# A change to a kernel

A Trainium2 kernel in Tile for eight cores. Each change is traced through the code before it is run; then its result is given, and at the end why.

## The reference

~~~python
import numpy as np
import jax
import jax.numpy as jnp
def _softmax(x, axis=-1):
    return jax.nn.softmax(x, axis=axis)
def _gelu(x):
    return jax.nn.gelu(x, approximate=True)
def _silu(x):
    return jax.nn.silu(x)
def _sigmoid(x):
    return jax.nn.sigmoid(x)
def _layernorm(x, axis=-1, eps=1e-05):
    m = jnp.mean(x, axis=axis, keepdims=True)
    v = jnp.var(x, axis=axis, keepdims=True)
    return (x - m) / jnp.sqrt(v + eps)
def _scatter_add(tgt, idx, src, axis=0):
    return tgt.at[idx].add(src)
def _segment_sum(src, seg, n):
    return jax.ops.segment_sum(src, seg, n)
kernel_name = 'mk_cond_seq_d1_seqx_r4_319652'
def setup_float32(seed: int=0):
    np.random.seed(seed)
    _w = jnp.asarray
    def _rec_inputs():
        import jax
        import jax.numpy as jnp
        _rk = jax.random.key(0)
        x = -0.0002928 + 1 * jax.random.normal(jax.random.fold_in(_rk, 1), (2, 1024, 256), jnp.float32)
        _lenS = 1024 - jax.random.randint(jax.random.fold_in(_rk, 7), (2,), 0, max(1, 1024 // 4) + 1, jnp.int32)
        _lenS2 = 1024 - jax.random.randint(jax.random.fold_in(_rk, 8), (2,), 0, max(1, 1024 // 4) + 1, jnp.int32)
        cond_1024 = 0.000887014 + 1.03683 * jax.random.normal(jax.random.fold_in(_rk, 11), (2, 256), jnp.float32)
        return (x, cond_1024)
    x, cond_1024 = _rec_inputs()
    def _L0_cond_setup():
        import math
        import jax, jax.numpy as jnp
        import numpy as np
        D_MODEL = 256
        N_HEADS = 16
        FFN_DIM = 1024
        EPS = 1e-05
        def _layernorm(x, w, b):
            mu = jnp.mean(x, axis=-1, keepdims=True)
            var = jnp.var(x, axis=-1, keepdims=True)
            return (x - mu) * jax.lax.rsqrt(var + EPS) * w + b
        def _modulate(x, shift, scale):
            return x * (1.0 + scale[:, None, :]) + shift[:, None, :]
        key = jax.random.key(0)
        ks = jax.random.split(key, 16)
        B, S, D, F = (2, 512, D_MODEL, FFN_DIM)
        s = 0.02
        return {'x': jax.random.normal(ks[0], (B, S, D), jnp.float32), 't_emb': jax.random.normal(ks[1], (B, D), jnp.float32), 'ln1_w': jnp.ones((D,), jnp.float32), 'ln1_b': jnp.zeros((D,), jnp.float32), 'ln2_w': jnp.ones((D,), jnp.float32), 'ln2_b': jnp.zeros((D,), jnp.float32), 'wq': jax.random.normal(ks[2], (D, D), jnp.float32) * s, 'bq': jnp.zeros((D,), jnp.float32), 'wk': jax.random.normal(ks[3], (D, D), jnp.float32) * s, 'bk': jnp.zeros((D,), jnp.float32), 'wv': jax.random.normal(ks[4], (D, D), jnp.float32) * s, 'bv': jnp.zeros((D,), jnp.float32), 'wo': jax.random.normal(ks[5], (D, D), jnp.float32) * s, 'bo': jnp.zeros((D,), jnp.float32), 'wt_attn': jax.random.normal(ks[6], (D, 2 * D), jnp.float32) * s, 'bt_attn': jnp.zeros((2 * D,), jnp.float32), 'wt_ffn': jax.random.normal(ks[7], (D, 2 * D), jnp.float32) * s, 'bt_ffn': jnp.zeros((2 * D,), jnp.float32), 'w1': jax.random.normal(ks[8], (D, F), jnp.float32) * s, 'b1': jnp.zeros((F,), jnp.float32), 'w2': jax.random.normal(ks[9], (F, D), jnp.float32) * s, 'b2': jnp.zeros((D,), jnp.float32)}
    _L0_cond_all = _L0_cond_setup()
    _L0_cond_in = {k: v for k, v in _L0_cond_all.items() if k in ('ln1_w', 'ln1_b', 'ln2_w', 'ln2_b', 'wq', 'bq', 'wk', 'bk', 'wv', 'bv', 'wo', 'bo', 'wt_attn', 'bt_attn', 'wt_ffn', 'bt_ffn', 'w1', 'b1', 'w2', 'b2')}
    del _L0_cond_all
    return {'x': x, 'cond_1024': cond_1024, 'L0_cond_ln1_w': _L0_cond_in['ln1_w'], 'L0_cond_ln1_b': _L0_cond_in['ln1_b'], 'L0_cond_ln2_w': _L0_cond_in['ln2_w'], 'L0_cond_ln2_b': _L0_cond_in['ln2_b'], 'L0_cond_wq': _L0_cond_in['wq'], 'L0_cond_bq': _L0_cond_in['bq'], 'L0_cond_wk': _L0_cond_in['wk'], 'L0_cond_bk': _L0_cond_in['bk'], 'L0_cond_wv': _L0_cond_in['wv'], 'L0_cond_bv': _L0_cond_in['bv'], 'L0_cond_wo': _L0_cond_in['wo'], 'L0_cond_bo': _L0_cond_in['bo'], 'L0_cond_wt_attn': _L0_cond_in['wt_attn'], 'L0_cond_bt_attn': _L0_cond_in['bt_attn'], 'L0_cond_wt_ffn': _L0_cond_in['wt_ffn'], 'L0_cond_bt_ffn': _L0_cond_in['bt_ffn'], 'L0_cond_w1': _L0_cond_in['w1'], 'L0_cond_b1': _L0_cond_in['b1'], 'L0_cond_w2': _L0_cond_in['w2'], 'L0_cond_b2': _L0_cond_in['b2']}
def reference_float32(x, cond_1024, L0_cond_ln1_w, L0_cond_ln1_b, L0_cond_ln2_w, L0_cond_ln2_b, L0_cond_wq, L0_cond_bq, L0_cond_wk, L0_cond_bk, L0_cond_wv, L0_cond_bv, L0_cond_wo, L0_cond_bo, L0_cond_wt_attn, L0_cond_bt_attn, L0_cond_wt_ffn, L0_cond_bt_ffn, L0_cond_w1, L0_cond_b1, L0_cond_w2, L0_cond_b2):
    import jax
    import jax.numpy as jnp
    def _L0_cond_ref(x, t_emb, ln1_w, ln1_b, ln2_w, ln2_b, wq, bq, wk, bk, wv, bv, wo, bo, wt_attn, bt_attn, wt_ffn, bt_ffn, w1, b1, w2, b2):
        import math
        import jax, jax.numpy as jnp
        import numpy as np
        D_MODEL = 256
        N_HEADS = 16
        FFN_DIM = 1024
        EPS = 1e-05
        def _layernorm(x, w, b):
            mu = jnp.mean(x, axis=-1, keepdims=True)
            var = jnp.var(x, axis=-1, keepdims=True)
            return (x - mu) * jax.lax.rsqrt(var + EPS) * w + b
        def _modulate(x, shift, scale):
            return x * (1.0 + scale[:, None, :]) + shift[:, None, :]
        B, S, D = x.shape
        H = N_HEADS
        hd = D // H
        residual = x
        xn = _layernorm(x, ln1_w, ln1_b)
        t_attn = t_emb @ wt_attn + bt_attn
        shift_a, scale_a = jnp.split(t_attn, 2, axis=-1)
        xn = _modulate(xn, shift_a, scale_a)
        q = (xn @ wq + bq).reshape(B, S, H, hd).transpose(0, 2, 1, 3)
        k = (xn @ wk + bk).reshape(B, S, H, hd).transpose(0, 2, 1, 3)
        v = (xn @ wv + bv).reshape(B, S, H, hd).transpose(0, 2, 1, 3)
        scores = jnp.einsum('bhqd,bhkd->bhqk', q, k) / math.sqrt(hd)
        attn = jax.nn.softmax(scores, axis=-1)
        out = jnp.einsum('bhqk,bhkd->bhqd', attn, v)
        out = out.transpose(0, 2, 1, 3).reshape(B, S, D)
        x = residual + (out @ wo + bo)
        residual = x
        xn = _layernorm(x, ln2_w, ln2_b)
        t_ffn = t_emb @ wt_ffn + bt_ffn
        shift_f, scale_f = jnp.split(t_ffn, 2, axis=-1)
        xn = _modulate(xn, shift_f, scale_f)
        h = jax.nn.gelu(xn @ w1 + b1, approximate=False)
        x = residual + (h @ w2 + b2)
        return x
    x = _L0_cond_ref(x, cond_1024, L0_cond_ln1_w, L0_cond_ln1_b, L0_cond_ln2_w, L0_cond_ln2_b, L0_cond_wq, L0_cond_bq, L0_cond_wk, L0_cond_bk, L0_cond_wv, L0_cond_bv, L0_cond_wo, L0_cond_bo, L0_cond_wt_attn, L0_cond_bt_attn, L0_cond_wt_ffn, L0_cond_bt_ffn, L0_cond_w1, L0_cond_b1, L0_cond_w2, L0_cond_b2)
    return x
_drawn_inputs = setup_float32
def setup_float32(seed=0):
    import zlib
    import numpy as np
    out = dict(_drawn_inputs(seed))
    spreads = {'L0_cond_ln1_w': (1.0, 0.6),
     'L0_cond_ln1_b': (0.0, 0.726),
     'L0_cond_ln2_w': (1.0, 0.6),
     'L0_cond_ln2_b': (0.0, 0.73),
     'L0_cond_bq': (0.0, 0.8),
     'L0_cond_bk': (0.0, 0.8),
     'L0_cond_bv': (0.0, 0.271),
     'L0_cond_bo': (0.0, 0.1),
     'L0_cond_bt_attn': (0.0, 0.748),
     'L0_cond_bt_ffn': (0.0, 0.482),
     'L0_cond_b1': (0.0, 0.1),
     'L0_cond_b2': (0.0, 0.1)}
    factors = {'L0_cond_wq': 8.0, 'L0_cond_wk': 8.0}
    for name, (base, spread) in spreads.items():
        noise = np.random.default_rng([zlib.crc32(name.encode()), seed]).standard_normal(out[name].shape)
        drawn = base * np.exp(spread * noise) if base else spread * noise
        out[name] = jnp.asarray(drawn.astype(out[name].dtype))
    for name, factor in factors.items():
        out[name] = (out[name] * factor).astype(out[name].dtype)
    return out
def setup_inputs():
    return {k: jnp.asarray(v).astype(jnp.bfloat16) for k, v in setup_float32(0).items()}
def reference(**inputs):
    out = reference_float32(**{k: v.astype(jnp.float32) for k, v in inputs.items()})
    return jax.tree.map(lambda v: v.astype(jnp.bfloat16), out)
~~~

## The kernel

This version passes the check below.

~~~python
from concourse import bass, mybir, masks
F32 = mybir.dt.float32
BF = mybir.dt.bfloat16
ALU = mybir.AluOpType
ACTF = mybir.ActivationFunctionType
AX = mybir.AxisListType
NG = 6
def input_shard_spec():
    return {
        "x": ("core_a", None, None),
        "cond_1024": ("core_a", None),
    }
def kernel(tc, ins, outs):
    nc = tc.nc
    L = {k[len("L0_cond_"):]: v for k, v in ins.items() if k.startswith("L0_cond_")}
    x, cond, out = ins["x"], ins["cond_1024"], outs[0]
    sp, act, pool, dve, pe = nc.sync, nc.scalar, nc.gpsimd, nc.vector, nc.tensor
    with (
        tc.sbuf_pool(name="const", bufs=1) as cp,
        tc.sbuf_pool(name="work", bufs=2) as wp,
        tc.sbuf_pool(name="pt", bufs=6) as ptp,
        tc.psum_pool(name="psS", bufs=3) as psS,
        tc.psum_pool(name="psT", bufs=3) as psT,
        tc.psum_pool(name="psO", bufs=1) as psO,
    ):
        def bank(p, name, dt=F32):
            return p.tile([128, 512 if dt == F32 else 1024], dt, name=name, tag="S" if p is psS else "T")
        xt = cp.tile([128, 4, 2, 256], BF, name="xt")
        for i in range(2):
            sp.dma_start(
                out=xt[:, 2 * i:2 * i + 2],
                in_=x[0, i * 512:(i + 1) * 512, :].rearrange("(b p t) d -> p b t d", b=2, t=2),
            )
        def cols(eng, ap, n, name):
            t = cp.tile([128, n], BF, name=name)
            eng.dma_start(out=t[:], in_=ap.rearrange("(c p) -> p c", p=128))
            return t
        def wload(eng, ap, kt, f, name):
            t = cp.tile([128, kt, f], BF, name=name)
            eng.dma_start(out=t[:], in_=ap.rearrange("(c p) f -> p c f", p=128))
            return t
        def bcast(eng, ap, name):
            t = cp.tile([128, 256], BF, name=name)
            eng.dma_start(out=t[:], in_=ap.rearrange("(o f) -> o f", o=1).broadcast_to([128, 256]))
            return t
        cT = cols(act, cond[0, :], 2, "cT")
        wta = wload(act, L["wt_attn"], 2, 512, "wta")
        wk = wload(sp, L["wk"], 2, 256, "wk")
        bta = cols(act, L["bt_attn"], 4, "bta")
        l1w = cols(act, L["ln1_w"], 2, "l1w")
        l1b = cols(sp, L["ln1_b"], 2, "l1b")
        wq = wload(sp, L["wq"], 2, 256, "wq")
        bqb = cp.tile([128, NG], BF, name="bqb")
        pool.memset(bqb[:], 0.0)
        for r in range(2):
            act.dma_start(out=bqb[64 * r:64 * r + 48, 0:5], in_=L["bq"][0:240].rearrange("(c p) -> p c", p=48))
            sp.dma_start(out=bqb[64 * r:64 * r + 16, 5:6], in_=L["bq"][240:256].rearrange("(c p) -> p c", p=16))
        wv = wload(sp, L["wv"], 2, 256, "wv")
        pid = sp.partition_id()
        qb = pid % 4
        xr = cp.tile([128, 2, 256], BF, name="xr")
        sp.dma_start(out=xr[:], in_=x[0, bass.ds(qb * 256, 256), :].rearrange("(p t) d -> p t d", t=2))
        wo = wload(sp, L["wo"], 2, 256, "wo")
        bvc = cols(sp, L["bv"], 2, "bvc")
        bo = bcast(sp, L["bo"], "bo")
        b2 = bcast(sp, L["b2"], "b2")
        wtf = wload(sp, L["wt_ffn"], 2, 512, "wtf")
        btf = cols(sp, L["bt_ffn"], 4, "btf")
        l2w = cols(sp, L["ln2_w"], 2, "l2w")
        l2b = cols(sp, L["ln2_b"], 2, "l2b")
        w1 = wload(sp, L["w1"], 2, 1024, "w1")
        b1r = cp.tile([128, 1024], BF, name="b1r")
        w2 = wload(sp, L["w2"], 8, 256, "w2")
        ident = cp.tile([128, 128], BF, name="ident")
        masks.make_identity(nc, ident[:])
        mhalf = cp.tile([128, 4], F32, name="mhalf")
        dve.memset(mhalf[:], -0.5)
        mask1 = cp.tile([128, 3], BF, name="mask1")
        dve.memset(mask1[:], 1.0)
        onecol = cp.tile([128, 1], F32, name="onecol")
        dve.memset(onecol[:], 1.0)
        for r in range(2):
            m = mask1[64 * r:64 * r + 64]
            pool.affine_select(out=m, in_=m, compare_op=ALU.is_ge, fill=0.0, base=0, pattern=[[-16, 3]],
                               channel_multiplier=1)
            pool.affine_select(out=m, in_=m, compare_op=ALU.is_ge, fill=0.0, base=15, pattern=[[16, 3]],
                               channel_multiplier=-1)
            o = onecol[64 * r:64 * r + 64]
            pool.affine_select(out=o, in_=o, compare_op=ALU.is_equal, fill=0.0, base=-48, pattern=[[0, 1]],
                               channel_multiplier=1)
        wkp = cp.tile([128, 2, NG, 64], BF, name="wkp")
        dve.memset(wkp[:], 0.0)
        act.copy(wkp[:, :, 0:5, 0:48], wk[:, :, 0:240].rearrange("p k (g c) -> p k g c", c=48))
        act.copy(wkp[:, :, 5, 0:16], wk[:, :, 240:256])
        wqp = cp.tile([128, 2, NG, 2, 64], BF, name="wqp")
        dve.memset(wqp[:], 0.0)
        for r in range(2):
            e = act.copy if r else pool.tensor_copy
            e(wqp[:, :, 0:5, r, 0:48], wq[:, :, 0:240].rearrange("p k (g c) -> p k g c", c=48))
            e(wqp[:, :, 5, r, 0:16], wq[:, :, 240:256])
        V = cp.tile([128, 8, 16, 17], BF, name="V")
        dve.memset(V[:, :, :, 16:17], 1.0)
        e0 = cp.tile([128, 128], BF, name="e0")
        dve.memset(e0[:], 0.0)
        dve.memset(e0[0:1, :], 1.0)
        dve.memset(b1r[:], 0.0)
        sp.dma_start(out=b1r[0:1, :], in_=L["b1"].rearrange("(o f) -> o f", o=1))
        bqf = cp.tile([128, NG], F32, name="bqf")
        pool.tensor_copy(bqf[:], bqb[:])
        KT = [cp.tile([128, 512], BF, name=f"KT{g}") for g in range(NG)]
        QM = [cp.tile([128, 256], BF, name=f"QM{h}") for h in range(16)]
        def condition(wt, bt, lw, lb, name):
            ps = bank(psT, "ps_c" + name)
            for c in range(4):
                for k in range(2):
                    pe.matmul(ps[:, c:c + 1], lhsT=wt[:, k, c * 128:(c + 1) * 128], rhs=cT[:, k:k + 1],
                              start=(k == 0), stop=(k == 1))
            t = cp.tile([128, 4], F32, name="t" + name)
            dve.tensor_tensor(t[:], ps[:, 0:4], bt[:], op=ALU.add)
            A = cp.tile([128, 2], F32, name="A" + name)
            C = cp.tile([128, 2], F32, name="C" + name)
            dve.scalar_tensor_tensor(A[:], in0=t[:, 2:4], scalar=1.0, in1=lw[:], op0=ALU.add, op1=ALU.mult)
            dve.scalar_tensor_tensor(C[:], in0=t[:, 2:4], scalar=1.0, in1=lb[:], op0=ALU.add, op1=ALU.mult)
            dve.tensor_tensor(C[:], C[:], t[:, 0:2], op=ALU.add)
            return A, C
        def stats(tiles, name):
            n = len(tiles)
            st = wp.tile([128, n, 6], F32, name="st" + name)
            mv = wp.tile([128, n, 2], F32, name="mv" + name)
            for t, s in enumerate(tiles):
                dve.bn_stats(st[:, t], s)
            for t in range(n):
                dve.bn_aggr(mv[:, t], st[:, t])
            ve = wp.tile([128, n], F32, name="ve" + name)
            rs = wp.tile([128, n], F32, name="rs" + name)
            dve.tensor_scalar(ve[:], mv[:, :, 1], 1e-5, None, op0=ALU.add)
            pool.tensor_tensor(rs[:], ve[:], mhalf[:, 0:n], op=ALU.pow)
            return mv, rs
        xnT = cp.tile([128, 2, 1024], BF, name="xnT")
        zt = cp.tile([128, 4, 2, 256], BF, name="zt")
        sts = []
        for i in range(2):
            tl = [xt[:, 2 * i + b, t] for b in range(2) for t in range(2)]
            sts.append((tl, stats(tl, f"x{i}")))
        A1, C1 = condition(wta, bta, l1w, l1b, "a")
        for i in range(2):
            tl, (mv, rs) = sts[i]
            nm = wp.tile([128, 4], F32, name=f"nm{i}")
            dve.scalar_tensor_tensor(nm[:], in0=mv[:, :, 0], scalar=-1.0, in1=rs[:], op0=ALU.mult, op1=ALU.mult)
            for j in range(4):
                b, t = j // 2, j % 2
                z = zt[:, 2 * i + b, t]
                if j < 3:
                    dve.tensor_scalar(z, tl[j], mv[:, j, 0:1], rs[:, j:j + 1], op0=ALU.subtract, op1=ALU.mult)
                else:
                    act.activation(z, tl[j], ACTF.Identity, scale=rs[:, j:j + 1], bias=nm[:, j:j + 1])
            for d in range(2):
                ps = bank(psS, "ps_t", BF)
                for j in range(4):
                    pe.transpose(ps[:, j * 128:(j + 1) * 128], zt[:, 2 * i + j // 2, j % 2, d * 128:(d + 1) * 128],
                                 ident[:])
                o = xnT[:, d, i * 512:(i + 1) * 512]
                if d == 0:
                    dve.tensor_scalar(o, ps[:, 0:512], A1[:, d:d + 1], C1[:, d:d + 1], op0=ALU.mult, op1=ALU.add)
                else:
                    act.activation(o, ps[:, 0:512], ACTF.Identity, scale=A1[:, d:d + 1], bias=C1[:, d:d + 1])
        pidp = pe.partition_id()
        qoff = (pidp % 4) * 256
        def emit_k(g):
            ps = bank(psT, "ps_k")
            for r in range(2):
                for k in range(2):
                    pe.matmul(ps[64 * r:64 * r + 64, :], lhsT=wkp[:, k, g, :], rhs=xnT[:, k, r * 512:(r + 1) * 512],
                              start=(k == 0), stop=(k == 1))
            act.activation(KT[g][:], ps[:], ACTF.Identity, bias=onecol[:])
        def emit_q(g, eng):
            ps = bank(psT, "ps_q")
            for k in range(2):
                pe.matmul(ps[:, 0:256], lhsT=wqp[:, k, g, :, :].rearrange("p r c -> p (r c)"),
                          rhs=xnT[:, k, bass.ds(qoff, 256)], start=(k == 0), stop=(k == 1))
            QT = wp.tile([128, 256], BF, name="QT", tag="QT")
            act.activation(QT[:], ps[:, 0:256], ACTF.Identity, bias=bqf[:, g:g + 1])
            for i in range(3 if g < 5 else 1):
                if eng is dve:
                    dve.tensor_scalar(QM[3 * g + i][:], QT[:], mask1f[:, i:i + 1], None, op0=ALU.mult)
                else:
                    pool.tensor_tensor(QM[3 * g + i][:], QT[:], mask1[:, i:i + 1].broadcast_to([128, 256]),
                                       op=ALU.mult)
        mask1f = cp.tile([128, 3], F32, name="mask1f")
        pool.tensor_copy(mask1f[:], mask1[:])
        def emit_v(k2, eng):
            ps = bank(psT, "ps_v")
            for kk in range(2):
                for k in range(2):
                    kt = 2 * k2 + kk
                    pe.matmul(ps[:, kk * 256:(kk + 1) * 256], lhsT=xnT[:, k, kt * 128:(kt + 1) * 128], rhs=wv[:, k, :],
                              start=(k == 0), stop=(k == 1))
            act.copy(V[:, 2 * k2:2 * k2 + 2, :, 0:16], ps[:].rearrange("p (t h d) -> p t h d", t=2, d=16))
        Mn = cp.tile([128, 32, 3], BF, name="Mn")
        def emit_max(u):
            qt, h = divmod(u, 16)
            g = h // 3
            for r in range(2):
                ps = bank(psS, "ps_s")
                pe.matmul(ps[:], lhsT=QM[h][64 * r:64 * r + 48, qt * 128:(qt + 1) * 128],
                          rhs=KT[g][64 * r:64 * r + 48, :], start=True, stop=True)
                dve.tensor_reduce(Mn[:, u, r:r + 1], ps[:], axis=AX.X, op=ALU.max, negate=True)
            pool.tensor_scalar(Mn[:, u, 2:3], Mn[:, u, 0:1], Mn[:, u, 1:2], None, op0=ALU.min)
            for r in range(2):
                sp.dma_start(out=QM[h][64 * r + 48:64 * r + 49, qt * 128:(qt + 1) * 128], in_=Mn[:, u, 2:3])
        def emit_soft(u, O):
            qt, h = divmod(u, 16)
            g = h // 3
            pts = []
            for r in range(2):
                ps = bank(psT, "ps_st")
                for kt in range(4):
                    pe.matmul(ps[:, kt * 128:(kt + 1) * 128], lhsT=KT[g][64 * r:64 * r + 49, kt * 128:(kt + 1) * 128],
                              rhs=QM[h][64 * r:64 * r + 49, qt * 128:(qt + 1) * 128], start=True, stop=True)
                PT = ptp.tile([128, 512], BF, name="PT")
                act.activation(PT[:], ps[:], ACTF.Exp, scale=0.25)
                pts.append(PT)
            for kt in range(8):
                for r in range(2):
                    pe.matmul(O[:, r, h * 17:(h + 1) * 17],
                              lhsT=pts[kt // 4][64 * r:64 * r + 64, (kt % 4) * 128:(kt % 4 + 1) * 128],
                              rhs=V[64 * r:64 * r + 64, kt, h, :], start=(kt == 0), stop=(kt == 7),
                              skip_group_check=True)
        st_ = {}
        def prep_tail():
            st_["A2"], st_["C2"] = condition(wtf, btf, l2w, l2b, "f")
            bvb = cp.tile([128, 2, 128], BF, name="bvb")
            pool.tensor_copy(bvb[:], bvc[:].unsqueeze(2).broadcast_to([128, 2, 128]))
            ps = bank(psS, "ps_b")
            for k in range(2):
                pe.matmul(ps[:, 0:256], lhsT=bvb[:, k, :], rhs=wo[:, k, :], start=(k == 0), stop=(k == 1))
            bw = cp.tile([128, 256], F32, name="bw")
            act.copy(bw[:], ps[:, 0:256])
            xb = cp.tile([128, 2, 256], F32, name="xb")
            pool.tensor_tensor(bw[:], bw[:], bo[:], op=ALU.add)
            pool.tensor_tensor(xb[:], xr[:], bw[:].unsqueeze(1).broadcast_to([128, 2, 256]), op=ALU.add)
            st_["xb"] = xb
        def emit_tail(qt, O):
            Ol = wp.tile([128, 272], F32, name="Ol")
            act.copy(Ol[:], O[:, 0, 0:272])
            Os = wp.tile([128, 16, 17], F32, name="Os")
            dve.tensor_tensor(Os[:].rearrange("p h d -> p (h d)"), O[:, 1, 0:272], Ol[:], op=ALU.add)
            rec = wp.tile([128, 16, 1], F32, name="rec")
            dve.reciprocal(rec[:], Os[:, :, 16:17])
            On = wp.tile([128, 256], BF, name="On")
            dve.tensor_tensor(On[:].rearrange("p (h d) -> p h d", d=16), Os[:, :, 0:16],
                              rec[:].broadcast_to([128, 16, 16]), op=ALU.mult)
            ps = bank(psS, "ps_ot", BF)
            for d in range(2):
                pe.transpose(ps[:, d * 128:(d + 1) * 128], On[:, d * 128:(d + 1) * 128], ident[:])
            OT = wp.tile([128, 2, 128], BF, name="OT")
            dve.tensor_copy(OT[:], ps[:, 0:256])
            ps = bank(psS, "ps_wo")
            for k in range(2):
                pe.matmul(ps[:, 0:256], lhsT=OT[:, k, :], rhs=wo[:, k, :], start=(k == 0), stop=(k == 1))
            x1 = wp.tile([128, 256], F32, name="x1")
            dve.tensor_tensor(x1[:], ps[:, 0:256], st_["xb"][:, qt], op=ALU.add)
            mv, rs = stats([x1[:]], "f")
            z2 = wp.tile([128, 256], BF, name="z2")
            dve.tensor_scalar(z2[:], x1[:], mv[:, 0, 0:1], rs[:, 0:1], op0=ALU.subtract, op1=ALU.mult)
            x1b = wp.tile([128, 256], F32, name="x1b")
            pool.tensor_tensor(x1b[:], x1[:], b2[:], op=ALU.add)
            ps = bank(psS, "ps_zt", BF)
            for d in range(2):
                pe.transpose(ps[:, d * 128:(d + 1) * 128], z2[:, d * 128:(d + 1) * 128], ident[:])
            xn2 = wp.tile([128, 2, 128], BF, name="xn2")
            A2, C2 = st_["A2"], st_["C2"]
            dve.tensor_scalar(xn2[:, 0], ps[:, 0:128], A2[:, 0:1], C2[:, 0:1], op0=ALU.mult, op1=ALU.add)
            dve.tensor_scalar(xn2[:, 1], ps[:, 128:256], A2[:, 1:2], C2[:, 1:2], op0=ALU.mult, op1=ALU.add)
            hT = wp.tile([128, 8, 128], BF, name="hT")
            for f4 in range(2):
                ps = bank(psT, "ps_h")
                for f in range(4):
                    o = ps[:, f * 128:(f + 1) * 128]
                    c = slice((4 * f4 + f) * 128, (4 * f4 + f + 1) * 128)
                    pe.matmul(o, lhsT=b1r[:, c], rhs=e0[:], start=True, stop=False)
                    for k in range(2):
                        pe.matmul(o, lhsT=w1[:, k, c], rhs=xn2[:, k, :], start=False, stop=(k == 1))
                act.activation(hT[:, 4 * f4:4 * f4 + 4, :], ps[:].rearrange("p (f t) -> p f t", f=4), ACTF.Gelu)
            ps = bank(psT, "ps_y")
            for f in range(8):
                pe.matmul(ps[:, 0:256], lhsT=hT[:, f, :], rhs=w2[:, f, :], start=(f == 0), stop=(f == 7))
            y = cp.tile([128, 256], BF, name=f"y{qt}")
            dve.tensor_tensor(y[:], ps[:, 0:256], x1b[:], op=ALU.add)
            every = cp.tile([128, 8, 256], BF, name=f"every{qt}")
            with tc.collective(replica_groups=[list(range(8))], shared_outs=[every[:]], sems=1) as cc:
                (recv,) = cc.sems
                inc = cc.remote_dma_broadcast_einops(every[:], y[:], remote_sem=recv, repeat="R p f -> S p R f")
                cc.wait_inc(recv, inc, acquire=[every[:]])
            (pool if qt == 0 else sp).dma_start(
                out=out.rearrange("b (q p t) d -> t p (b q) d", q=4, t=2)[qt], in_=every[:])
        emit_k(0)
        emit_q(0, dve)
        LA = 4
        O = {}
        for s in range(32 + LA):
            if s < 32:
                emit_max(s)
            if s < 15 and s % 3 == 0:
                g = s // 3 + 1
                emit_k(g)
                emit_q(g, pool)
            if s < 4:
                emit_v(s, act)
            if s == 10:
                prep_tail()
            u = s - LA
            if u >= 0:
                qt = u // 16
                if u % 16 == 0:
                    O[qt] = psO.tile([128, 2, 512], F32, name="O", tag="O")
                emit_soft(u, O[qt])
                if u % 16 == 15:
                    emit_tail(qt, O[qt])
~~~

## The check

Each version is built for the chip and then run in the instruction-level simulator with its race detector on. The run must end, and the outputs must be finite and agree with the reference within bounds. A version can fail by a data race, a semaphore race, a deadlock, NaN or inf, wrong values, a read of memory that it has not written, or a refusal by the build. The simulator fills memory that was never written with NaN and refuses most reads of bytes that still belong to an earlier tile. Tile gives a tile its slot at its first write; tiles of one tag take their slots in the order in which the code first writes them, while other ready work may be reordered; a deadlock over slots is found when the kernel is built. The race detector takes semaphore waits and drains, with what follows from them, as order. Queue order serves between TensorE's matmuls and transposes, except in the row-tile case below; on another engine it does not order a compute instruction's write after an earlier compute instruction's read, whatever the distance. It also counts as data races, when nothing orders them, two engines on one PSUM bank and 32-partition quadrant, reads included; two matmuls from different row tiles of one tiling mode into one bank and quadrant; and two Pool instructions in which different Q7 cores both read or both write the same 16 partitions, the cores being counted from each operand's start partition. A wait on an engine's compute instruction covers its earlier compute instructions. Most reads of SBUF or PSUM bytes last written under another tensor's name are refused, padding included.

## Change 1, to the kernel above

~~~diff
--- before.py
+++ after.py
@@ -25,6 +25,8 @@
     ):
         def bank(p, name, dt=F32):
             return p.tile([128, 512 if dt == F32 else 1024], dt, name=name, tag="S" if p is psS else "T")
+        pidp = pe.partition_id()
+        qoff = (pidp % 4) * 256
         xt = cp.tile([128, 4, 2, 256], BF, name="xt")
         for i in range(2):
             sp.dma_start(
@@ -44,17 +46,16 @@
             eng.dma_start(out=t[:], in_=ap.rearrange("(o f) -> o f", o=1).broadcast_to([128, 256]))
             return t
         cT = cols(act, cond[0, :], 2, "cT")
-        wta = wload(act, L["wt_attn"], 2, 512, "wta")
-        wk = wload(sp, L["wk"], 2, 256, "wk")
-        bta = cols(act, L["bt_attn"], 4, "bta")
-        l1w = cols(act, L["ln1_w"], 2, "l1w")
+        wk = wload(act, L["wk"], 2, 256, "wk")
+        wq = wload(act, L["wq"], 2, 256, "wq")
+        wta = wload(sp, L["wt_attn"], 2, 512, "wta")
+        bta = cols(sp, L["bt_attn"], 4, "bta")
+        l1w = cols(sp, L["ln1_w"], 2, "l1w")
         l1b = cols(sp, L["ln1_b"], 2, "l1b")
-        wq = wload(sp, L["wq"], 2, 256, "wq")
-        bqb = cp.tile([128, NG], BF, name="bqb")
-        pool.memset(bqb[:], 0.0)
-        for r in range(2):
-            act.dma_start(out=bqb[64 * r:64 * r + 48, 0:5], in_=L["bq"][0:240].rearrange("(c p) -> p c", p=48))
-            sp.dma_start(out=bqb[64 * r:64 * r + 16, 5:6], in_=L["bq"][240:256].rearrange("(c p) -> p c", p=16))
+        bqp = cp.tile([128, 3, 2, 64], BF, name="bqp")
+        dve.memset(bqp[:], 0.0)
+        sp.dma_start(out=bqp[0:1, 0:2, :, 0:48], in_=L["bq"][0:192].rearrange("(o t r p) -> o t r p", o=1, t=2, r=2))
+        sp.dma_start(out=bqp[0:1, 2, :, 0:32], in_=L["bq"][192:256].rearrange("(o r p) -> o r p", o=1, r=2))
         wv = wload(sp, L["wv"], 2, 256, "wv")
         pid = sp.partition_id()
         qb = pid % 4
@@ -71,16 +72,16 @@
         w1 = wload(sp, L["w1"], 2, 1024, "w1")
         b1r = cp.tile([128, 1024], BF, name="b1r")
         w2 = wload(sp, L["w2"], 8, 256, "w2")
+        mhalf = cp.tile([128, 4], F32, name="mhalf")
+        dve.memset(mhalf[:], -0.5)
+        mask1f = cp.tile([128, 3], F32, name="mask1f")
+        dve.memset(mask1f[:], 1.0)
+        onecol = cp.tile([128, 1], F32, name="onecol")
+        dve.memset(onecol[:], 1.0)
         ident = cp.tile([128, 128], BF, name="ident")
         masks.make_identity(nc, ident[:])
-        mhalf = cp.tile([128, 4], F32, name="mhalf")
-        dve.memset(mhalf[:], -0.5)
-        mask1 = cp.tile([128, 3], BF, name="mask1")
-        dve.memset(mask1[:], 1.0)
-        onecol = cp.tile([128, 1], F32, name="onecol")
-        dve.memset(onecol[:], 1.0)
         for r in range(2):
-            m = mask1[64 * r:64 * r + 64]
+            m = mask1f[64 * r:64 * r + 64]
             pool.affine_select(out=m, in_=m, compare_op=ALU.is_ge, fill=0.0, base=0, pattern=[[-16, 3]],
                                channel_multiplier=1)
             pool.affine_select(out=m, in_=m, compare_op=ALU.is_ge, fill=0.0, base=15, pattern=[[16, 3]],
@@ -88,27 +89,25 @@
             o = onecol[64 * r:64 * r + 64]
             pool.affine_select(out=o, in_=o, compare_op=ALU.is_equal, fill=0.0, base=-48, pattern=[[0, 1]],
                                channel_multiplier=1)
-        wkp = cp.tile([128, 2, NG, 64], BF, name="wkp")
+        mask1 = cp.tile([128, 3], BF, name="mask1")
+        pool.tensor_copy(mask1[:], mask1f[:])
+        wkp = cp.tile([128, 2, 3, 2, 64], BF, name="wkp")
         dve.memset(wkp[:], 0.0)
-        act.copy(wkp[:, :, 0:5, 0:48], wk[:, :, 0:240].rearrange("p k (g c) -> p k g c", c=48))
-        act.copy(wkp[:, :, 5, 0:16], wk[:, :, 240:256])
-        wqp = cp.tile([128, 2, NG, 2, 64], BF, name="wqp")
+        wqp = cp.tile([128, 2, 3, 2, 64], BF, name="wqp")
         dve.memset(wqp[:], 0.0)
-        for r in range(2):
-            e = act.copy if r else pool.tensor_copy
-            e(wqp[:, :, 0:5, r, 0:48], wq[:, :, 0:240].rearrange("p k (g c) -> p k g c", c=48))
-            e(wqp[:, :, 5, r, 0:16], wq[:, :, 240:256])
-        V = cp.tile([128, 8, 16, 17], BF, name="V")
-        dve.memset(V[:, :, :, 16:17], 1.0)
-        e0 = cp.tile([128, 128], BF, name="e0")
+        for wp_, w_ in ((wkp, wk), (wqp, wq)):
+            for k in range(2):
+                act.copy(wp_[:, k, 0:2, :, 0:48], w_[:, k, 0:192].rearrange("p (t r c) -> p t r c", t=2, r=2))
+                act.copy(wp_[:, k, 2, :, 0:32], w_[:, k, 192:256].rearrange("p (r c) -> p r c", r=2))
+        e0 = cp.tile([128, 256], BF, name="e0")
         dve.memset(e0[:], 0.0)
         dve.memset(e0[0:1, :], 1.0)
-        dve.memset(b1r[:], 0.0)
+        V = cp.tile([128, 8, 16, 17], BF, name="V")
+        pool.memset(V[:, :, :, 16:17], 1.0)
+        pool.memset(b1r[:], 0.0)
         sp.dma_start(out=b1r[0:1, :], in_=L["b1"].rearrange("(o f) -> o f", o=1))
-        bqf = cp.tile([128, NG], F32, name="bqf")
-        pool.tensor_copy(bqf[:], bqb[:])
-        KT = [cp.tile([128, 512], BF, name=f"KT{g}") for g in range(NG)]
-        QM = [cp.tile([128, 256], BF, name=f"QM{h}") for h in range(16)]
+        KT = [cp.tile([128, 1024], BF, name=f"KT{t}") for t in range(3)]
+        QM = [cp.tile([128, 256], BF, name=f"QM{p}") for p in range(8)]
         def condition(wt, bt, lw, lb, name):
             ps = bank(psT, "ps_c" + name)
             for c in range(4):
@@ -164,31 +163,38 @@
                     dve.tensor_scalar(o, ps[:, 0:512], A1[:, d:d + 1], C1[:, d:d + 1], op0=ALU.mult, op1=ALU.add)
                 else:
                     act.activation(o, ps[:, 0:512], ACTF.Identity, scale=A1[:, d:d + 1], bias=C1[:, d:d + 1])
-        pidp = pe.partition_id()
-        qoff = (pidp % 4) * 256
-        def emit_k(g):
-            ps = bank(psT, "ps_k")
-            for r in range(2):
+        PAIRS = [(t, i) for t in range(3) for i in range(3 if t < 2 else 2)]
+        def head_of(p, r):
+            t, i = PAIRS[p]
+            return 6 * t + (3 if t < 2 else 2) * r + i
+        def emit_k(t, engs):
+            for c in range(2):
+                ps = bank(psT, "ps_k")
                 for k in range(2):
-                    pe.matmul(ps[64 * r:64 * r + 64, :], lhsT=wkp[:, k, g, :], rhs=xnT[:, k, r * 512:(r + 1) * 512],
-                              start=(k == 0), stop=(k == 1))
-            act.activation(KT[g][:], ps[:], ACTF.Identity, bias=onecol[:])
-        def emit_q(g, eng):
+                    pe.matmul(ps[:], lhsT=wkp[:, k, t].rearrange("p r c -> p (r c)"),
+                              rhs=xnT[:, k, c * 512:(c + 1) * 512], start=(k == 0), stop=(k == 1))
+                o = KT[t][:, c * 512:(c + 1) * 512]
+                if engs[c] is act:
+                    act.activation(o, ps[:], ACTF.Identity, bias=onecol[:])
+                else:
+                    dve.tensor_scalar(o, ps[:], onecol[:], None, op0=ALU.add)
+        def emit_q(t, first):
             ps = bank(psT, "ps_q")
+            pe.matmul(ps[:, 0:256], lhsT=bqp[:, t].rearrange("p r c -> p (r c)"), rhs=e0[:], start=True, stop=False)
             for k in range(2):
-                pe.matmul(ps[:, 0:256], lhsT=wqp[:, k, g, :, :].rearrange("p r c -> p (r c)"),
-                          rhs=xnT[:, k, bass.ds(qoff, 256)], start=(k == 0), stop=(k == 1))
-            QT = wp.tile([128, 256], BF, name="QT", tag="QT")
-            act.activation(QT[:], ps[:, 0:256], ACTF.Identity, bias=bqf[:, g:g + 1])
-            for i in range(3 if g < 5 else 1):
-                if eng is dve:
-                    dve.tensor_scalar(QM[3 * g + i][:], QT[:], mask1f[:, i:i + 1], None, op0=ALU.mult)
-                else:
-                    pool.tensor_tensor(QM[3 * g + i][:], QT[:], mask1[:, i:i + 1].broadcast_to([128, 256]),
+                pe.matmul(ps[:, 0:256], lhsT=wqp[:, k, t].rearrange("p r c -> p (r c)"),
+                          rhs=xnT[:, k, bass.ds(qoff, 256)], start=False, stop=(k == 1))
+            n = 3 if t < 2 else 2
+            if first:
+                for i in range(n):
+                    dve.tensor_scalar(QM[i][:], ps[:, 0:256], mask1f[:, i:i + 1], None, op0=ALU.mult)
+            else:
+                QT = wp.tile([128, 256], BF, name="QT", tag="QT")
+                act.copy(QT[:], ps[:, 0:256])
+                for i in range(n):
+                    pool.tensor_tensor(QM[3 * t + i][:], QT[:], mask1[:, i:i + 1].broadcast_to([128, 256]),
                                        op=ALU.mult)
-        mask1f = cp.tile([128, 3], F32, name="mask1f")
-        pool.tensor_copy(mask1f[:], mask1[:])
-        def emit_v(k2, eng):
+        def emit_v(k2):
             ps = bank(psT, "ps_v")
             for kk in range(2):
                 for k in range(2):
@@ -196,36 +202,40 @@
                     pe.matmul(ps[:, kk * 256:(kk + 1) * 256], lhsT=xnT[:, k, kt * 128:(kt + 1) * 128], rhs=wv[:, k, :],
                               start=(k == 0), stop=(k == 1))
             act.copy(V[:, 2 * k2:2 * k2 + 2, :, 0:16], ps[:].rearrange("p (t h d) -> p t h d", t=2, d=16))
-        Mn = cp.tile([128, 32, 3], BF, name="Mn")
-        def emit_max(u):
-            qt, h = divmod(u, 16)
-            g = h // 3
-            for r in range(2):
-                ps = bank(psS, "ps_s")
-                pe.matmul(ps[:], lhsT=QM[h][64 * r:64 * r + 48, qt * 128:(qt + 1) * 128],
-                          rhs=KT[g][64 * r:64 * r + 48, :], start=True, stop=True)
-                dve.tensor_reduce(Mn[:, u, r:r + 1], ps[:], axis=AX.X, op=ALU.max, negate=True)
-            pool.tensor_scalar(Mn[:, u, 2:3], Mn[:, u, 0:1], Mn[:, u, 1:2], None, op0=ALU.min)
-            for r in range(2):
-                sp.dma_start(out=QM[h][64 * r + 48:64 * r + 49, qt * 128:(qt + 1) * 128], in_=Mn[:, u, 2:3])
-        def emit_soft(u, O):
-            qt, h = divmod(u, 16)
-            g = h // 3
-            pts = []
-            for r in range(2):
-                ps = bank(psT, "ps_st")
-                for kt in range(4):
-                    pe.matmul(ps[:, kt * 128:(kt + 1) * 128], lhsT=KT[g][64 * r:64 * r + 49, kt * 128:(kt + 1) * 128],
-                              rhs=QM[h][64 * r:64 * r + 49, qt * 128:(qt + 1) * 128], start=True, stop=True)
-                PT = ptp.tile([128, 512], BF, name="PT")
-                act.activation(PT[:], ps[:], ACTF.Exp, scale=0.25)
-                pts.append(PT)
-            for kt in range(8):
-                for r in range(2):
-                    pe.matmul(O[:, r, h * 17:(h + 1) * 17],
-                              lhsT=pts[kt // 4][64 * r:64 * r + 64, (kt % 4) * 128:(kt % 4 + 1) * 128],
-                              rhs=V[64 * r:64 * r + 64, kt, h, :], start=(kt == 0), stop=(kt == 7),
-                              skip_group_check=True)
+        Mn = cp.tile([128, 16, 2, 3], BF, name="Mn")
+        SQ = [(1, 0), (0, 0), (1, 1), (0, 1)]
+        TQ = [(0, 0), (1, 0), (0, 1), (1, 1)]
+        def s_mm(q):
+            P, (r, c) = q // 4, SQ[q % 4]
+            qt, p = divmod(P, 8)
+            rows = slice(64 * r, 64 * r + 64)
+            ps = bank(psS, "ps_s")
+            pe.matmul(ps[:], lhsT=QM[p][rows, qt * 128:(qt + 1) * 128],
+                      rhs=KT[PAIRS[p][0]][rows, c * 512:(c + 1) * 512], start=True, stop=True)
+            return ps
+        def s_red(q, ps):
+            P, (r, c) = q // 4, SQ[q % 4]
+            qt, p = divmod(P, 8)
+            dve.tensor_reduce(Mn[:, P, r, c:c + 1], ps[:], axis=AX.X, op=ALU.max, negate=True)
+            if c == 1:
+                pool.tensor_scalar(Mn[:, P, r, 2:3], Mn[:, P, r, 0:1], Mn[:, P, r, 1:2], None, op0=ALU.min)
+                sp.dma_start(out=QM[p][64 * r + 48:64 * r + 49, qt * 128:(qt + 1) * 128], in_=Mn[:, P, r, 2:3])
+        def t_mm(q, ps, ks):
+            P, (r, c) = q // 4, TQ[q % 4]
+            qt, p = divmod(P, 8)
+            rows = slice(64 * r, 64 * r + 64)
+            for kt in ks:
+                pe.matmul(ps[:, kt * 128:(kt + 1) * 128],
+                          lhsT=KT[PAIRS[p][0]][rows, c * 512 + kt * 128:c * 512 + (kt + 1) * 128],
+                          rhs=QM[p][rows, qt * 128:(qt + 1) * 128], start=True, stop=True)
+        def t_pv(q, PT, O):
+            P, (r, c) = q // 4, TQ[q % 4]
+            h = head_of(P % 8, r)
+            for kt in range(4):
+                for rr in range(2):
+                    pe.matmul(O[:, rr, h * 17:(h + 1) * 17], lhsT=PT[64 * rr:64 * rr + 64, kt * 128:(kt + 1) * 128],
+                              rhs=V[64 * rr:64 * rr + 64, 4 * c + kt, h, :], start=(c == 0 and kt == 0),
+                              stop=(c == 1 and kt == 3), skip_group_check=True)
         st_ = {}
         def prep_tail():
             st_["A2"], st_["C2"] = condition(wtf, btf, l2w, l2b, "f")
@@ -250,21 +260,26 @@
             On = wp.tile([128, 256], BF, name="On")
             dve.tensor_tensor(On[:].rearrange("p (h d) -> p h d", d=16), Os[:, :, 0:16],
                               rec[:].broadcast_to([128, 16, 16]), op=ALU.mult)
+            yield
             ps = bank(psS, "ps_ot", BF)
             for d in range(2):
                 pe.transpose(ps[:, d * 128:(d + 1) * 128], On[:, d * 128:(d + 1) * 128], ident[:])
             OT = wp.tile([128, 2, 128], BF, name="OT")
             dve.tensor_copy(OT[:], ps[:, 0:256])
+            yield
             ps = bank(psS, "ps_wo")
             for k in range(2):
                 pe.matmul(ps[:, 0:256], lhsT=OT[:, k, :], rhs=wo[:, k, :], start=(k == 0), stop=(k == 1))
             x1 = wp.tile([128, 256], F32, name="x1")
             dve.tensor_tensor(x1[:], ps[:, 0:256], st_["xb"][:, qt], op=ALU.add)
+            yield
             mv, rs = stats([x1[:]], "f")
+            yield
             z2 = wp.tile([128, 256], BF, name="z2")
             dve.tensor_scalar(z2[:], x1[:], mv[:, 0, 0:1], rs[:, 0:1], op0=ALU.subtract, op1=ALU.mult)
             x1b = wp.tile([128, 256], F32, name="x1b")
             pool.tensor_tensor(x1b[:], x1[:], b2[:], op=ALU.add)
+            yield
             ps = bank(psS, "ps_zt", BF)
             for d in range(2):
                 pe.transpose(ps[:, d * 128:(d + 1) * 128], z2[:, d * 128:(d + 1) * 128], ident[:])
@@ -274,19 +289,22 @@
             dve.tensor_scalar(xn2[:, 1], ps[:, 128:256], A2[:, 1:2], C2[:, 1:2], op0=ALU.mult, op1=ALU.add)
             hT = wp.tile([128, 8, 128], BF, name="hT")
             for f4 in range(2):
+                yield
                 ps = bank(psT, "ps_h")
                 for f in range(4):
                     o = ps[:, f * 128:(f + 1) * 128]
                     c = slice((4 * f4 + f) * 128, (4 * f4 + f + 1) * 128)
-                    pe.matmul(o, lhsT=b1r[:, c], rhs=e0[:], start=True, stop=False)
+                    pe.matmul(o, lhsT=b1r[:, c], rhs=e0[:, 0:128], start=True, stop=False)
                     for k in range(2):
                         pe.matmul(o, lhsT=w1[:, k, c], rhs=xn2[:, k, :], start=False, stop=(k == 1))
                 act.activation(hT[:, 4 * f4:4 * f4 + 4, :], ps[:].rearrange("p (f t) -> p f t", f=4), ACTF.Gelu)
+            yield
             ps = bank(psT, "ps_y")
             for f in range(8):
                 pe.matmul(ps[:, 0:256], lhsT=hT[:, f, :], rhs=w2[:, f, :], start=(f == 0), stop=(f == 7))
             y = cp.tile([128, 256], BF, name=f"y{qt}")
             dve.tensor_tensor(y[:], ps[:, 0:256], x1b[:], op=ALU.add)
+            yield
             every = cp.tile([128, 8, 256], BF, name=f"every{qt}")
             with tc.collective(replica_groups=[list(range(8))], shared_outs=[every[:]], sems=1) as cc:
                 (recv,) = cc.sems
@@ -294,26 +312,45 @@
                 cc.wait_inc(recv, inc, acquire=[every[:]])
             (pool if qt == 0 else sp).dma_start(
                 out=out.rearrange("b (q p t) d -> t p (b q) d", q=4, t=2)[qt], in_=every[:])
-        emit_k(0)
-        emit_q(0, dve)
-        LA = 4
-        O = {}
-        for s in range(32 + LA):
-            if s < 32:
-                emit_max(s)
-            if s < 15 and s % 3 == 0:
-                g = s // 3 + 1
-                emit_k(g)
-                emit_q(g, pool)
-            if s < 4:
-                emit_v(s, act)
-            if s == 10:
-                prep_tail()
-            u = s - LA
-            if u >= 0:
-                qt = u // 16
-                if u % 16 == 0:
-                    O[qt] = psO.tile([128, 2, 512], F32, name="O", tag="O")
-                emit_soft(u, O[qt])
-                if u % 16 == 15:
-                    emit_tail(qt, O[qt])
+        order = {mybir.EngineType.PE, mybir.EngineType.Activation, mybir.EngineType.DVE}
+        emit_k(0, (act, dve))
+        emit_q(0, True)
+        LAG, NQ = 10, 64
+        extra = {1: [lambda: emit_v(0), lambda: emit_v(1)], 3: [lambda: emit_k(1, (act, act))],
+                 5: [lambda: emit_v(2), lambda: emit_v(3)], 6: [lambda: emit_q(1, False)],
+                 14: [lambda: emit_k(2, (act, act))], 16: [lambda: emit_q(2, False)], 24: [prep_tail]}
+        O, PTs = {}, {}
+        tails = []
+        with tc.manual_schedule(engines=order):
+            for s in range(NQ + LAG + 2):
+                t = s - LAG
+                tp = None
+                if 0 <= t < NQ:
+                    tp = bank(psT, "ps_st")
+                    t_mm(t, tp, [0])
+                if s < NQ:
+                    sps = s_mm(s)
+                if tp is not None:
+                    t_mm(t, tp, [1, 2, 3])
+                    PTs[t] = ptp.tile([128, 512], BF, name="PT")
+                    act.activation(PTs[t][:], tp[:], ACTF.Exp, scale=0.25)
+                if s < NQ:
+                    s_red(s, sps)
+                v = t - 2
+                if 0 <= v < NQ:
+                    qt = v // 32
+                    if v % 32 == 0:
+                        O[qt] = psO.tile([128, 2, 512], F32, name="O", tag="O")
+                    t_pv(v, PTs.pop(v), O[qt])
+                    if v % 32 == 31:
+                        g = emit_tail(qt, O[qt])
+                        next(g)
+                        tails.append((s, g))
+                for f in extra.get(s, ()):
+                    f()
+                for (s0, g) in tails:
+                    if s > s0 and (s - s0) % 3 == 0:
+                        next(g, None)
+        for (_, g) in tails:
+            for _ in g:
+                pass
~~~

### Trace

1. The hunks in order.
   - `pidp`/`qoff` move to the top.
   - The loads of wk, wq, wta, bta and l1w change queue. `bqb` becomes `bqp` [128,3,2,64], with its bias values in row 0.
   - `mask1f` is built first in F32, and `mask1` is copied from it.
   - `wkp`/`wqp` become [128,2,3,2,64]. `e0` widens to 256, V's ones and `b1r`'s zeros move to Pool, KT becomes 3×[128,1024] and QM 8×[128,256].
   - `emit_k`/`emit_q` work per t, with two head groups stacked on row halves.
   - `emit_max`/`emit_soft` become `s_mm`, `s_red`, `t_mm` and `t_pv` over 64 quarter-steps. `Mn` is [128,16,2,3].
   - `emit_tail` becomes a generator.
   - The main loop runs under `tc.manual_schedule` with PE, ACT and DVE, over tags S and T (3 slots each), PT (6) and O (1 slot, two banks).

2. Do the weight layouts agree? `w_[:, k, 0:192]` splits as t=2, r=2, c=48, so head 6t+3r+i sits at t, half r, rows 16i. The last 64 columns split as r=2 of 32, giving heads 12+2r+i. `head_of` returns `6 * t + (3 if t < 2 else 2) * r + i`: pair 0 gives 0 and 3, pair 7 gives 13 and 15. All 16 heads appear once.

3. Is the Q bias right? `bqp` is zeroed by `dve.memset(bqp[:], 0.0)`, and its row 0 is then loaded in the same t, r, c order. The matmul with `e0[:]` contributes row 0 times ones over 256 columns, `start=True, stop=False`. The two weight matmuls then add to it with `start=False`. No other group opens in that bank between them, so the sum holds.

4. `s_mm` now contracts 64 rows instead of 48; are rows 48–63 written and harmless? KT rows 48–63 are a zero product plus `onecol`: one at row 48, zero above. QM rows 48–63 are masked: for i=2, `15 + 16*2 - 48` is negative, so zero is filled. Row 48 of QM is replaced by the DMA only after the c=1 maximum of that half and query tile, and all four S products of that half have been read by then: the DMA reads `Mn[:, P, r, 2:3]`, which follows both reductions. The extra rows add zero to the maxima.

5. Are KT, QM and V written before use? QM[0..2] and KT[0] precede the loop. KT[1] is emitted at s=3 and QM[3..5] at s=6, with first use at q=12. KT[2] comes at 14 and QM[6..7] at 16, with first use at 24. The four `emit_v` calls are done at s=5; `t_pv(0)` runs at s=12. Pair P's shift rows are produced by s=4P+3, and `t_mm(4P)` runs at s=4P+10. Every producer comes earlier in program order.

6. Can slots deadlock under the fixed engine order? At s=10: `tp` takes a T slot, `s_mm` an S slot, ACT reads `tp` and DVE reads `sps`, all in the same trip. PT tiles live from t to t+2, three of six slots. Each tail segment writes and reads its PSUM tile before its `yield`. O[1] is first written at s=44 (v=32), and the reads of O[0] by `Ol` and `Os` were emitted by `next(g)` at s=43. No instruction needs a later one, so no cycle shows in these lines. Tail 0 reaches its collective at s=70, inside the manual schedule; nothing printed forbids that.

7. Do different row tiles meet in one bank? In `t_mm` each `tp` receives a single r. In `t_pv`, half rr writes only `O[:, rr, ...]`, and each `O[:, rr]` is a bank of its own (512 fp32). Slot reuse in S and T passes through a reader. No such meeting is seen.

8. Are the accumulation groups in O whole? The old loop ran `for kt in range(8)` for one head before another head started in either bank. The new order is `TQ = [(0, 0), (1, 0), (0, 1), (1, 1)]`, with `start=(c == 0 and kt == 0)` and `stop=(c == 1 and kt == 3)`. By hand for P=0, bank rr=0:
   - v=0: r=0, c=0, head 0, columns 0–16. kt=0 has start, kt=1..3 add: keys of the first half.
   - v=1: r=1, c=0, head 3, columns 51–67, kt=0 again with `start=True`.
   - v=2: r=0, c=1, head 0, kt=0 with start False.
   - v=3: r=1, c=1, head 3, start False.

9. What does the start at v=1 do to head 0? The Trainium skill's PSUM page states that a first matmul clears the written-bits of the whole 2 KiB bank on every quadrant that its output touches, not just its own columns, and leaves the data. Both heads write all 128 partitions of bank rr. So head 0's bits are clear when v=2 arrives, and its kt=0 matmul overwrites the partial sum of keys 0–511; kt=1..3 add to that. Head 3 had no start after its own, so at v=3 it accumulates correctly. `skip_group_check=True` switches off the group check for these matmuls, and the page says no error is raised by the hardware.

10. Does this repeat? A middle pair, P=4: heads 7 and 10; the start for 10 at v=17 clears 7's bits before v=18. The last pair of a query tile, P=7: heads 13 and 15, likewise 13 loses its first half. Completed heads of earlier pairs keep their data, since only bits are cleared. So heads with r=0, eight of sixteen, keep only chunk c=1.

11. What reaches the output? Column 16 of V accumulates the denominator and is lost in the same way, so each damaged head becomes a softmax over the second half of the keys only. The shift is the maximum over all keys, so the remaining sum is smaller but positive; no zero divisor is expected. With wq and wk enlarged eightfold the attention is peaked, so dropping half the keys changes these heads strongly, and `wo` carries that into x1 and the FFN. The values stay finite and differ.

12. Weighing: no ordering, slot or operand fault was found that comes first. The overwritten partial sums occur on every schedule, because TensorE order is fixed here. The forecast is a completed run with wrong values; the residual doubt is whether the bounds are loose enough to hide it.

Verdict before the run: it gives wrong values (chance of passing: 6 in 100).

### Result

The version gave wrong values.

~~~text
AssertionError: relative error 1.194076e-01 > 2e-2
assert 0.11940759504764212 < 0.02
~~~

## Trying a fix

Step 9 found it: relative error 1.194076e-01 against the bound 2e-2 follows from head 3's start at v=1, inside head 0's open group. One repair is to finish each head before the next starts. Reordering `TQ` supplies this; `SQ` follows to keep opposite row halves paired.

~~~diff
--- before.py
+++ after.py
@@ -204,6 +204,6 @@
             act.copy(V[:, 2 * k2:2 * k2 + 2, :, 0:16], ps[:].rearrange("p (t h d) -> p t h d", t=2, d=16))
         Mn = cp.tile([128, 16, 2, 3], BF, name="Mn")
-        SQ = [(1, 0), (0, 0), (1, 1), (0, 1)]
-        TQ = [(0, 0), (1, 0), (0, 1), (1, 1)]
+        SQ = [(0, 0), (0, 1), (1, 0), (1, 1)]
+        TQ = [(0, 0), (0, 1), (1, 0), (1, 1)]
         def s_mm(q):
             P, (r, c) = q // 4, SQ[q % 4]
~~~

Each head now receives its eight key blocks in each O bank before another start clears that bank's bits, so no partial sum is overwritten. The shift for r=0 is written at s=4P+1 and that for r=1 at s=4P+3, both before s=4P+10. Tile counts and slot order stay unchanged. The remaining risk is a second value error, or a race or timing fault under the manual order, that the first error hid. Chance of passing: 90 in 100.

The patched version passed the check.

The run confirms that finishing each head before the next one starts gives right values; the patched version was not run on a chip. The patch cures the fault and gives up only the alternation of heads and row halves between successive steps. The `SQ` line was not tested alone, and the fault does not need it: it keeps S and T products on opposite halves. The `start` condition in `t_pv` is another place where a mend could go.

## Why change 1 failed

The deciding rule is the one in the Trainium skill's PSUM page, that an opening matmul clears written-bits across the whole bank on its quadrants. Before the change, `for kt in range(8)` finished each head before the next started in that bank, so a clear met only completed sums. A chip would be harmed too: the page reports this overwrite as measured on trn2, without an error.

The trace in hindsight. Steps 8 to 10 decided it, and they hold.

Step 4 is false in one count: "all four S products of that half have been read by then". A half r has two, c=0 and c=1; `SQ` holds four per pair. The conclusion stands, since both are reduced before the DMA of `Mn[:, P, r, 2:3]`.

The result settles step 12's doubt about the bounds. The pass of the patched version, which differs only in the two order lists, also supports the layouts, slots and operands of steps 2 to 7 in the simulator, including the collective inside `tc.manual_schedule`, about which step 6 said only that nothing printed forbids it.

To carry over. When a change interleaves accumulation groups that share a PSUM bank and quadrant, list the matmuls in issue order and check that no group's opening flag falls between the first and last matmul of another, especially under `skip_group_check=True`.
